# A change to a kernel

A Trainium2 kernel in raw Bass. Each change is traced through the code before it is run; then its result is given, and at the end why.

## The inputs

From the reference program:

~~~python
kernel_name = 'mk_seq_postln_d2_jaxref_r8_4c3368'
~~~

The reference program's inputs, by name, type and shape:

~~~text
L0_attn_x: float32 [4, 1024, 128]
L0_attn_w_qkv: float32 [8, 16, 48]
L0_attn_w_proj: float32 [8, 16, 16]
L0_attn_b_proj: float32 [128]
L0_ffn_W_router: float32 [128, 8]
L0_ffn_b_router: float32 [8]
L0_ffn_W1: float32 [8, 128, 512]
L0_ffn_b1: float32 [8, 512]
L0_ffn_W2: float32 [8, 512, 128]
L0_ffn_b2: float32 [8, 128]
L1_attn_a: float32 [128]
L1_attn_b: float32 [128]
L1_attn_out_w: float32 [128, 128]
L1_attn_out_b: float32 [128]
L1_attn_n1_w: float32 [128]
L1_attn_n2_w: float32 [128]
L1_attn_w1_w: float32 [512, 128]
L1_attn_w1_b: float32 [512]
L1_attn_w2_w: float32 [512, 128]
L1_attn_w2_b: float32 [512]
L1_attn_w3_w: float32 [128, 512]
L1_attn_w3_b: float32 [128]
L1_ffn_wqkv: float32 [2, 128, 1536]
L1_ffn_q_scale: float32 [2, 64]
L1_ffn_k_scale: float32 [2, 64]
L1_ffn_wo: float32 [2, 512, 128]
L1_ffn_ln_g: float32 [2, 128]
L1_ffn_ln_b: float32 [2, 128]
L1_ffn_w1: float32 [2, 128, 682]
L1_ffn_b1: float32 [2, 682]
L1_ffn_w2: float32 [2, 341, 128]
L1_ffn_b2: float32 [2, 128]
~~~

## The kernel

This version passes the check below. Parts that the changes do not touch are left out, as marked.

~~~python
from contextlib import ExitStack
import numpy as np
import concourse.bass as bass
from concourse import mybir
ALU = mybir.AluOpType
ACT = mybir.ActivationFunctionType
AX = mybir.AxisListType
F32 = mybir.dt.float32
BF16 = mybir.dt.bfloat16
U32 = mybir.dt.uint32
P = 128
B, N, C = 4, 1024, 128
T = B * N
NT = T // P
NS = T // 512
TB = N // P
H0, D0, G0 = 16, 8, 8
HG = 4
NG = B * H0 // HG
# ... lines 20 to 23 left out
NE, FE = 8, 512
HE = FE // P
HID1 = 512
H1 = HID1 // P
# ... lines 28 to 35 left out
EPS = 1e-5
class Chain:
    def __init__(self, eng, sem, settled):
        self.settled = settled
        self.eng, self.sem, self.base, self.n, self.done = eng, sem, 0, 0, 0
    def loop(self, turn, per):
        self.done += self.n
        self.base, self.n, self.per = self.done + turn * per, 0, per
    def close(self, turns):
        assert self.n == self.per, (self.n, self.per)
        self.done += turns * self.per
        self.base, self.n = self.done, 0
    def link(self, ins, settle=False):
        self.n += 1
        ins.then_inc(self.sem, 1)
        self.eng.wait_ge(self.sem, self.base + self.n)
        if settle:
            self.settle()
    def settle(self):
        self.eng.nop().then_inc(self.settled, 1)
# ... lines 56 to 65 left out
def network_kernel(nc, d, out):
    ctx = ExitStack()
    with ctx:
# ... lines 69 to 72 left out
        def sb(name, shape, dt=F32, at=ctx):
            return at.enter_context(nc.sbuf_tensor(name, shape, dt))
        PS = ctx.enter_context(nc.psum_tensor("PS", [P, 8, 512], F32))
        parts_dram = nc.dram_tensor("parts_dram", [2, 3, B * P, N], BF16, kind="Internal").ap()
        max_dram = nc.dram_tensor("max_dram", [NBUF, 3, HG * N], BF16, kind="Internal").ap()
        x_tm = sb("x_tm", [P, NT, C])
        ident = sb("ident", [P, P])
        identb = sb("identb", [P, P], BF16)
        o_all = sb("o_all", [P, NG, 2, HG, HG * D0])
        neghalf = sb("neghalf", [P, 8])
# ... lines 83 to 89 left out
        cols1 = sb("cols1", [P, 4])
        a_tanh = sb("a_tanh", [P, 1])
# ... lines 92 to 94 left out
        at = ExitStack()
# ... lines 96 to 105 left out
        pre = ExitStack()
        xcm = sb("xcm", [P, T], at=pre)
        qk32 = sb("qk32", [P, 2, 2, N], at=pre)
        parts = sb("parts", [P, 2, 2, 3, N], BF16, at=pre)
        res = sb("res", [P, N], at=pre)
        pre.close()
        probs = sb("probs", [P, 2, HG, N], at=at)
        at.close()
        rt = ExitStack()
        x_cm = sb("x_cm", [P, T], at=rt)
        w_all = sb("w_all", [P, NT, NE], at=rt)
# ... lines 117 to 122 stand in the diff
        y1 = sb("y1", [P, 2, 4, C], at=pj)
        xs = sb("xs", [P, 2, 4, C], at=pj)
        xc = sb("xc", [P, 2, 512], at=pj)
        st6 = sb("st6", [P, 2, 4, 6], at=pj)
        mv = sb("mv", [P, 2, 4, 2], at=pj)
        rstd = sb("rstd", [P, 2, 4], at=pj)
        lg = sb("lg", [P, 2, 4, NE], at=pj)
        v8 = sb("v8", [P, 2, 4, 8], at=pj)
        ix8 = sb("ix8", [P, 2, 4, 8], U32, at=pj)
        ixf = sb("ixf", [P, 2, 4, 2], at=pj)
        gap = sb("gap", [P, 2, 4], at=pj)
        e2 = sb("e2", [P, 2, 4], at=pj)
        wpair = sb("wpair", [P, 2, 3, 4], at=pj)
        hot = sb("hot", [P, 2, 2, 4, NE], at=pj)
        wts = sb("wts", [P, 2, 4, NE], at=pj)
# ... lines 138 to 165 stand in the diff
        n_all = o_all[:].rearrange("p g a t c -> p (g a t c)")
        wl = sb("wl", [P, L2, 3 * INNER], at=lo)
        wo = sb("wo", [P, L2, PAIRS, C], at=lo)
        ff1 = sb("ff1", [P, L2, 2, HF * P], at=lo)
        ff2 = sb("ff2", [P, L2, HF, C], at=lo)
        ffb1 = sb("ffb1", [P, L2, 2, HF], at=lo)
        ffb2 = sb("ffb2", [P, L2, C], at=lo)
# ... lines 173 to 177 left out
        yl = sb("yl", [P, 2, 4, C], at=lo)
        xl = sb("xl", [P, 2, 4, C], at=lo)
# ... lines 180 to 205 left out
        (const_ready, blocks_zeroed, weights_loaded, x_loaded) = \
            sems("const_ready blocks_zeroed weights_loaded x_loaded")
# ... lines 208 to 214 left out
        (ost_ready, oT_done, ocm_ready, proj_done, sum_ready, var_ready, rstd_ready, x1_ready, x1T_done) = \
            sems("ost_ready oT_done ocm_ready proj_done sum_ready var_ready rstd_ready x1_ready x1T_done")
        (xc_ready, route_done, gap_ready, e2_ready, wts_ready, wT_done, wT_ready, b2_done, acc_ready) = \
            sems("xc_ready route_done gap_ready e2_ready wts_ready wT_done wT_ready b2_done acc_ready")
        (cm_ready, experts_loaded, out_stored) = \
            sems("cm_ready experts_loaded out_stored")
# ... lines 221 to 223 left out
        (up_done, relu_done, down_done, moe_added) = \
            sems("up_done relu_done down_done moe_added")
        (mid_loaded, yin_ready, var2_ready, rstd2_ready, xr_ready, xrT_done, u_ready, scanned, ssm_done) = \
            sems("mid_loaded yin_ready var2_ready rstd2_ready xr_ready xrT_done u_ready scanned ssm_done")
        (x3_done, xrT2_done, xn_ready, z_ready, tanh_ready) = \
# ... lines 229 to 245 left out
        parts_stored = [[sem(f"parts_stored{b}_{w}") for w in "qk"] for b in range(B)]
# ... lines 247 to 249 left out
        RING, VALUES = 5, 3
        BODY_USES = len(ring_uses(True, True, True))
        NFULL = NG - 4
        WEIGHTS = 16 * (2 * G0 + 7)
# ... lines 254 to 273 left out
        def norm_stats(dve, ch, src, st, mvx, h, ready, square=None):
            for t in range(4):
                ins = dve.bn_stats(st[:, h, t, :], src[:, t, :])
            ch.link(ins, settle=True)
            for t in range(4):
                ins = dve.bn_aggr(mvx[:, h, t, :], st[:, h, t, :])
            if square is not None:
                ch.link(ins)
                ch.link(dve.tensor_tensor(square[:, h, :], mvx[:, h, :, 0], mvx[:, h, :, 0], ALU.mult))
                ins = dve.tensor_tensor(mvx[:, h, :, 1], mvx[:, h, :, 1], square[:, h, :], ALU.add)
            ins.then_inc(ready, 1)
        def rstds(pool, ch, pairs, base, ready, done, mvx, r):
            def pair(i):
                ch.loop(i, 2)
                for h in range(2):
                    pool.wait_ge(ready, base + i * 2 + h + 1)
                    ch.settle()
                    ch.link(pool.tensor_scalar(r[:, h, :], mvx[:, h, :, 1], EPS, None, ALU.add))
                    pool.tensor_tensor(r[:, h, :], r[:, h, :], neghalf[:, 0:4], ALU.pow).then_inc(done, 1)
            with pool.Fori(0, pairs) as i:
                pair(i)
            ch.close(pairs)
        def turn4(pe, bank, src, done):
            for t in range(4):
                mm = pe.transpose(PS[:, bank, t * P:(t + 1) * P], src(t), ident[:])
            mm.then_inc(done, 1)
        def four(bank):
            return PS[:, bank, :].rearrange("p (t c) -> p t c", t=4)
        def every4(row):
# ... lines 303 to 308 stand in the diff
                tile(b, 1, None if last else (b + 1, 0))
            with eng.Fori(0, B - 1) as b:
                if ch is not None:
                    ch.loop(b, 2 * per)
                both(b, False)
            if ch is not None:
                ch.close(B - 1)
            both(B - 1, True)
        NORMED = 3
        def tile_steps(eng, step, ch=None, per=0):
            for i in range(4):
                step(i, i, True, i >= 1, i >= 2)
            with eng.Fori(0, NT // 4 - 2) as it:
                if ch is not None:
                    ch.loop(it, 4 * per)
# ... lines 324 to 329 left out
        def settle(eng):
            eng.nop().then_inc(act_settled, 1)
        def wait(eng, what, value):
            if not isinstance(value, int) or value > 0:
                eng.wait_ge(what, value)
        block = ctx.enter_context(nc.Block())
        @block.sync
        def _(sp):
            for b in range(B):
                sp.dma_start(xcm[:, b * N:(b + 1) * N], d["x_cm"][:, b * N:(b + 1) * N]).then_inc(xcm_loaded[b], 16)
                if b == 0:
                    sp.wait_ge(blocks_zeroed, 2)
                    for g in range(G0):
                        c = C // G0
                        sp.dma_start(wq_bd[g * c:(g + 1) * c, 3 * g * c:3 * (g + 1) * c], d["w_qkv"][g])\
                          .then_inc(weights_loaded, 16)
                        sp.dma_start(wp_bd[g * c:(g + 1) * c, g * c:(g + 1) * c], d["w_proj"][g])\
                          .then_inc(weights_loaded, 16)
            sp.dma_start(x_tm[:], d["x_tm"]).then_inc(x_loaded, 16)
            sp.dma_start(bp_row[:], d["b_proj"].partition_broadcast(P)).then_inc(weights_loaded, 16)
            sp.dma_start(wr[:], d["w_router"]).then_inc(weights_loaded, 16)
            sp.dma_start(br_row[:], d["b_router"].partition_broadcast(P)).then_inc(weights_loaded, 16)
            sp.dma_start(b2s[:], d["moe_b2"]).then_inc(weights_loaded, 16)
            sp.dma_start(b1c[:], d["moe_b1"]).then_inc(weights_loaded, 16)
            sp.dma_start(cols1[:], d["cols1"]).then_inc(weights_loaded, 16)
            sp.dma_start(iota8[:], d["iota8"].partition_broadcast(P)).then_inc(weights_loaded, 16)
            for b in range(B):
                for w in range(2):
                    sp.wait_ge(split, 8 * b + 4 * w + 4)
                    sp.dma_start(parts_dram[w, :, b * P:(b + 1) * P, :].rearrange("s r t -> r s t"),
                                 parts[:, b % 2, w, :, :]).then_inc(parts_stored[b][w], 16)
            for stored in parts_stored:
                for one in stored:
                    sp.wait_ge(one, 16)
            sp.wait_ge(rows_filled, 3)
            def load_stack(g, u):
                for i in range(3):
                    for j in range(3):
                        r = (3 * i + j) * D0
                        for dst, w, part in ((qst, 0, i), (kst, 1, j)):
                            src = parts_dram[w, part, bass.ds(g * (HG * D0), HG * D0), :]\
                                .rearrange("(h d) t -> d h t", d=D0)
                            sp.dma_start(dst[r:r + D0, u, :, :], src).then_inc(stack_loaded[u], 16)
            def turn_max(it, u, used):
                sp.wait_ge(ring_used, used)
                sp.dma_start(max_dram[u].rearrange("s (r t) -> (s r) t", t=P), mT[:]).then_inc(max_stored, 16)
                sp.wait_ge(max_stored, 16 * (it * NBUF + u) + 16)
                sp.dma_start(qst[ZROWS:SROWS, u, :, :], max_dram[u].rearrange("s (h t) -> s h t", h=HG))\
# ... lines 378 to 381 left out
            def body(it, u, used, phase, nxt, aft):
                if aft:
                    it2, u2 = later(it, u, 2)
                    sp.wait_ge(st_ready, (it * NBUF + u) * (2 * HG * TB) + 1)
                    load_stack(it2 * NBUF + u2, u2)
                if nxt:
                    it1, u1 = later(it, u, 1)
                    turn_max(it1, u1, used + 32 + 16 * aft + 1)
            attention_bodies(sp, body)
            sp.wait_ge(out_norm, 2 * NG + 1)
# ... lines 392 to 398 stand in the diff
                sp.dma_start(dst, src).then_inc(mid_loaded, 16)
            sp.wait_ge(z_added, NS + 1)
            for dst, src in ((wl[:], d["wqkv"]), (wo[:], d["wo"]), (ff1[:], d["ff1"]), (ff2[:], d["ff2"]), (ffb1[:], d["ffb1"]),
                             (ffb2[:], d["ffb2"].partition_broadcast(P)), (lgb[:], d["lgb"]), (mask[:], d["mask"]),
                             (rot[:], d["rot"]), (qks[:], d["qks"].partition_broadcast(P))):
                sp.dma_start(dst, src).then_inc(late_loaded, 16)
            sp.wait_ge(kept, LNS + NS)
            sp.dma_start(out, x_tm[:]).then_inc(out_stored, 16)
            sp.wait_ge(out_stored, 16)
        @block.gpsimd
        def _(pool):
# ... lines 410 to 416 left out
            pool.memset(neghalf[:], -0.5).then_inc(const_ready, 1)
# ... lines 418 to 420 left out
                                   pattern=[[-1, P]], channel_multiplier=1).then_inc(const_ready, 1)
            ch.link(pool.memset(vaug[:], 0.0))
            ch.link(pool.memset(vaug[:, :, :, :, D0:D0 + 1], 1.0))
            pool.nop().then_inc(vaug_filled, 1)
            ch.link(pool.memset(qst[64:ZROWS, :, :, :].bitcast(F32), 0.0))
            pool.nop().then_inc(rows_filled, 1)
# ... lines 427 to 443 stand in the diff
            pool.nop().then_inc(late_filled, 1)
            for l in range(L2):
                def step(i, r, proj, scores, output):
                    n, u = l * NT + i, r % 2
                    if proj:
                        pool.wait_ge(qpart_ready, n + 1)
                        wait(pool, qT_done, n)
                        pool.tensor_tensor(qkr[:, 0, :], prod[:, 0, 0, :], prod[:, 0, 1, :], ALU.add).then_inc(q_rot, 1)
                        pool.wait_ge(kpart_ready, n + 1)
                        ch.link(pool.tensor_tensor(ksum[:], prod[:, 1, 0, :], prod[:, 1, 1, :], ALU.add))
                        pool.wait_ge(ssq_ready, 2 * n + 1)
                        ch.settle()
# ... lines 456 to 468 left out
                        pool.tensor_tensor(rqk[:, u, 0, :], rin[:, 0, :],
                                           neghalf[:, 0:1].broadcast_to([P, H2]), ALU.pow).then_inc(rqk_ready, 1)
# ... lines 471 to 474 left out
        def _(act):
# ... lines 476 to 501 left out
            act.wait_ge(split, 8 * B)
# ... lines 503 to 518 left out
            def prepare(k, b, h):
                n = b * 2 + h
                if k == 0:
                    act.wait_ge(oT_done, n + 1)
                    act.activation(ocm[:, h, :], PS[:, TURNS, :], ACT.Copy).then_inc(ocm_ready, 1)
                if k == 2:
                    act.wait_ge(x1T_done, n + 1)
                    act.activation(xc[:, h, :], PS[:, TURNS, :], ACT.Copy).then_inc(xc_ready, 1)
                    act.activation(x_cm[:, bass.ds(b * N + h * 512, 512)], PS[:, TURNS, :], ACT.Copy)\
                       .then_inc(cm_ready, 1)
                if k == 3:
                    act.wait_ge(gap_ready, n + 1)
                    act.activation(e2[:, h, :], gap[:, h, :], ACT.Exp).then_inc(e2_ready, 1)
                if k == 4:
                    act.wait_ge(wT_done, n + 1)
                    act.activation(wT[:, h, :], PS[0:NE, TURNS, :], ACT.Copy).then_inc(wT_ready, 1)
# ... lines 535 to 541 stand in the diff
                    for t in range(HE):
# ... lines 543 to 561 stand in the diff
                    act.wait_ge(gate_done, i * H1 + t + 1)
                    act.activation(sg[:, t % 2, :], PS[:, t % 2, :], ACT.Silu, bias=gu_b[:, 1, t:t + 1])\
                       .then_inc(silu_done, 1)
            act.wait_ge(z_added, NS + 1)
            def to_shifted(b, h, base):
                act.wait_ge(xlT_done, base + b * 2 + h + 1 + 1)
                settle(act)
                act.activation(h_all[0:64, b, h * 512:h * 512 + 512], PS[0:64, 4 * h, :], ACT.Copy)
                act.activation(h_all[64:P, b, h * 512 + 1:h * 512 + 513], PS[64:P, 4 * h, :], ACT.Copy)\
                   .then_inc(h_ready, 1)
            with act.Fori(0, B) as b:
                for h in range(2):
                    act.wait_ge(xlT_done, b * 2 + 1)
                    settle(act)
# ... lines 576 to 580 left out
            def keep_tile(i, u):
                at = (i % TB) * P
                act.activation(hs[:, u, :], h_all[:, i // TB, bass.ds(at, P)], ACT.Copy).then_inc(hs_ready, 1)
            for l in range(L2):
                act.wait_ge(h_ready, (l + 1) * NS + 1)
                def step(i, r, proj, scores, output):
# ... lines 587 to 595 left out
                    if proj:
                        wait(act, ssq_ready, 2 * n)
                        for k, done in enumerate((qp_done, kp_done)):
                            act.wait_ge(done, n + 1)
# ... lines 600 to 602 left out
                        act.activation(vring[:, r, :], PS[:, 2, :], ACT.Copy).then_inc(v_kept, 1)
# ... lines 604 to 648 left out
        def _(pe):
# ... lines 650 to 653 left out
            for b in range(B):
                pe.wait_ge(xcm_loaded[b], 16)
                for w, (done, evac) in enumerate(((q_done, q_evac), (k_done, k_evac))):
                    if b:
                        pe.wait_ge(evac, b)
                    for t in range(2):
                        mm = pe.matmul(PS[:, 2 * w + t, :], wq_bd[:, w * C:(w + 1) * C],
# ... lines 661 to 664 left out
                for t in range(TB):
                    mm = pe.matmul(PS[:, 4 + t // 4, (t % 4) * P:(t % 4 + 1) * P],
# ... lines 667 to 676 left out
            def max_unit(it, u, i):
# ... lines 678 to 680 left out
                bank = ring_slot()
# ... lines 682 to 684 left out
            def max_turn(it, u):
                pe.wait_ge(maxsplit, (it * NBUF + u) * 5 + 5)
                bank = ring_slot()
# ... lines 688 to 698 left out
            def value_unit(it, u, kt, half):
# ... lines 700 to 705 left out
                for h in range(HG):
                    mm = pe.matmul(PS[32 * h:32 * h + 32, VALUES + half, :], vaug[:, u, kt, h, :],
# ... lines 708 to 710 left out
            def out_turn(it, u, half):
                pe.wait_ge(o_evac, (it * NBUF + u) * 2 + half + 1 + 1)
                bank = ring_slot()
                for t in range(4):
                    mm = pe.transpose(PS[:, bank, t * P:(t + 1) * P],
# ... lines 716 to 746 left out
            def prepare(k, b, h):
                n = b * 2 + h
                if k == 0:
                    pe.wait_ge(ost_ready, n + 1)
                    turn4(pe, TURNS, lambda t: ost[:, h, t, :], oT_done)
                if k == 1:
                    pe.wait_ge(ocm_ready, n + 1)
                    wait(pe, acc_ready, n)
                    for t in range(4):
                        mm = pe.matmul(PS[:, PRODUCTS, t * P:(t + 1) * P], ocm[:, h, t * P:(t + 1) * P],
                                       wp_bd[:], start=True, stop=True)
                    mm.then_inc(proj_done, 1)
                if k == 2:
                    pe.wait_ge(x1_ready, n + 1)
                    turn4(pe, TURNS, lambda t: xs[:, h, t, :], x1T_done)
                if k == 3:
                    pe.wait_ge(xc_ready, n + 1)
                    for t in range(4):
                        mm = pe.matmul(PS[:, PRODUCTS, t * NE:(t + 1) * NE], xc[:, h, t * P:(t + 1) * P],
                                       wr[:], start=True, stop=True)
                    mm.then_inc(route_done, 1)
                if k == 4:
                    pe.wait_ge(wts_ready, n + 1)
                    pe.wait_ge(cm_ready, n + 1)
                    for t in range(4):
                        mm = pe.transpose(PS[0:NE, TURNS, t * P:(t + 1) * P], wts[:, h, t, :], ident[:])
                    mm.then_inc(wT_done, 1)
                if k == 5:
                    pe.wait_ge(wT_ready, n + 1)
                    for t in range(4):
                        mm = pe.matmul(PS[:, PRODUCTS, t * P:(t + 1) * P], wT[:, h, t * P:(t + 1) * P],
                                       b2s[:], start=True, stop=True)
                    mm.then_inc(b2_done, 1)
            pe.wait_ge(out_norm, 2 * NG + 1)
            for k in range(STEPS):
# ... lines 782 to 789 stand in the diff
                        pe.matmul(PS[:, t, :], w1s[:, e, t * P:(t + 1) * P], x_cm[:, bass.ds(i * 512, 512)],
                                  start=True, stop=True).then_inc(up_done, 1)
                def down(e):
                    m = i * NE + e
                    pe.wait_ge(relu_done, m * HE + 2 * HE)
                    pe.wait_ge(moe_added, m + 1)
                    for t in range(4):
                        for k in range(HE):
                            mm = pe.matmul(PS[:, 4 + e % 2, t * P:(t + 1) * P], hid[:, e % 2, k, t * P:(t + 1) * P],
                                           w2s[:, e, k, :], start=(k == 0), stop=(k == HE - 1))
                    mm.then_inc(down_done, 1)
                up(0)
# ... lines 802 to 828 stand in the diff
                for t in range(H1):
                    pe.wait_ge(gate_done, i * H1 + t + 1)
                    for w, done, bank in ((wg, g_done, 0), (wu, u_done, 2)):
                        pe.matmul(PS[:, bank + t % 2, :], w[:, t * P:(t + 1) * P], x_n[:, bass.ds(i * 512, 512)],
                                  start=True, stop=True).then_inc(done, 1)
                pe.wait_ge(gate_done, i * H1 + H1 + 2)
                wait(pe, z_added, i + 1)
                for t in range(4):
                    for k in range(H1):
                        mm = pe.matmul(PS[:, 4, t * P:(t + 1) * P], hm[:, k, t * P:(t + 1) * P], w3[:, k, :],
                                       start=(k == 0), stop=(k == H1 - 1))
                mm.then_inc(mlp_done, 1)
            pe.wait_ge(late_loaded, 16 * 10)
            def turned_inputs(src, ready, base):
                with pe.Fori(0, B) as b:
                    for h in range(2):
                        pe.wait_ge(ready, base + b * 2 + h + 1)
# ... lines 846 to 848 left out
            pe.wait_ge(h_ready, NS + 1)
            for l in range(L2):
                def step(i, r, proj, scores, output):
# ... lines 852 to 860 left out
                    if proj:
                        pe.wait_ge(hs_ready, n + 1)
                        for k, (done, free) in enumerate(((qp_done, qpart_ready), (kp_done, kpart_ready),
# ... lines 864 to 867 left out
                            pe.matmul(PS[:, k, :], hs[:, u, :], wl[:, l, k * INNER:(k + 1) * INNER],
                                      start=True, stop=True).then_inc(done, 1)
                    def half_scores(c):
# ... lines 871 to 873 left out
                        for h in range(4 * c, 4 * c + 4):
                            to = PS[:, 3 + h % 4 // 2, (h % 2) * 192:(h % 2) * 192 + 192]
                            pe.matmul(to, identb[:], mask[:, (i - 1) % TB, :], start=True, stop=False)
                            mm = pe.matmul(to, qz[:, h // 2, h % 2, :], kwin[:, w, h // 2, 64:256],
                                           start=False, stop=True)
                        mm.then_inc(sc_done, 1)
# ... lines 880 to 892 left out
                    def values(c):
# ... lines 894 to 897 left out
                        for chunk in range(2):
                            v = vring[:, (r + 1 + chunk) % 4, :]
                            for k in range(2):
                                h = 2 * c + k
                                mm = pe.matmul(PS[64 * k:64 * k + 64, 7, c * P:(c + 1) * P], v[:, h * DH:(h + 1) * DH],
# ... lines 903 to 918 left out
                    if output:
                        pe.wait_ge(oTs_ready, m + 1)
                        for c in range(PAIRS):
                            mm = pe.matmul(PS[:, 7, 0:C], oT[:, c, :], wo[:, l, c, :], start=(c == 0),
# ... lines 923 to 939 left out
                def forward(b, h, after):
# ... lines 941 to 954 left out
                    for t in range(4):
                        for k in range(HF):
                            mm = pe.matmul(PS[:, 4, t * P:(t + 1) * P], hf[:, k, t * P:(t + 1) * P], ff2[:, l, k, :],
# ... lines 958 to 966 left out
        def _(dve):
# ... lines 968 to 1018 left out
            def body(it, u, used, phase, nxt, aft):
# ... lines 1020 to 1024 left out
                for n, (what, i) in enumerate(ring_uses(nxt, aft, True)):
                    bank = ring_bank(phase + n)
# ... lines 1027 to 1049 left out
            def prepare(k, b, h):
                n = b * 2 + h
                if k == 0:
                    src = o_all[:, bass.ds(b * HG, HG), h, :, :].rearrange("p g t c -> p t g c")
                    dve.tensor_scalar(ost[:, h, :, :].rearrange("p t (g c) -> p t g c", g=HG), src, 1.0, None,
                                      ALU.mult).then_inc(ost_ready, 1)
                if k == 1:
# ... lines 1057 to 1065 left out
                    ins.then_inc(var_ready, 1)
                    dve.wait_ge(rstd_ready, n + 1)
# ... lines 1068 to 1071 left out
                if k == 3:
# ... lines 1073 to 1078 left out
                    dve.tensor_tensor(gap[:, h, :], v8[:, h, :, 1], v8[:, h, :, 0], ALU.subtract).then_inc(gap_ready, 1)
# ... lines 1080 to 1087 left out
                    for j in range(2):
                        ins = dve.tensor_tensor(hot[:, h, j, :, :], iota8[:].unsqueeze(1).broadcast_to([P, 4, NE]),
                                                ixf[:, h, :, j:j + 1].broadcast_to([P, 4, NE]), ALU.is_equal)
                    ch.link(ins)
                    for j in range(2):
                        ins = dve.tensor_tensor(hot[:, h, j, :, :], hot[:, h, j, :, :],
                                                wpair[:, h, j, :].unsqueeze(2).broadcast_to([P, 4, NE]), ALU.mult)
                    ch.link(ins)
                    ch.link(dve.tensor_tensor(wts[:, h, :, :], hot[:, h, 0, :, :], hot[:, h, 1, :, :], ALU.add))
                    dve.tensor_copy(w_all[:, bass.ds(b * TB + h * 4, 4), :], wts[:, h, :, :]).then_inc(wts_ready, 1)
                if k == 5:
                    dve.wait_ge(b2_done, n + 1)
                    dve.tensor_tensor(x_tm[:, bass.ds(b * TB + h * 4, 4), :], four(PRODUCTS), xs[:, h, :, :], ALU.add)\
                       .then_inc(acc_ready, 1)
            PREP_LINKS = 3 + 4 + 6
# ... lines 1103 to 1113 stand in the diff
                    dve.wait_ge(moe_added, m + 2)
                    for t in range(4):
                        x = x_tm[:, i * 4 + t, :]
                        ins = dve.scalar_tensor_tensor(out=x, in0=PS[:, 4 + e % 2, t * P:(t + 1) * P],
# ... lines 1118 to 1172 stand in the diff
                    dve.wait_ge(u_done, i * H1 + t + 1)
                    dve.wait_ge(silu_done, i * H1 + t + 1)
                    dve.wait_ge(mlp_done, i + 1)
                    dve.scalar_tensor_tensor(out=hm[:, t, :], in0=PS[:, 2 + t % 2, :], scalar=gu_b[:, 0, t:t + 1],
                                             in1=sg[:, t % 2, :], op0=ALU.add, op1=ALU.mult).then_inc(gate_done, 1)
                dve.wait_ge(mlp_done, i + 2)
                x = x_tm[:, bass.ds(i * 4, 4), :]
                dve.tensor_tensor(x, four(4), x, ALU.add).then_inc(z_added, 1)
            dve.wait_ge(z_added, NS + 1)
            ch.link(dve.memset(h_all[64:P, :, 0:1], 0.0))
            with dve.Fori(0, B) as b:
                ch.loop(b, 2)
# ... lines 1185 to 1202 left out
            for l in range(L2):
# ... lines 1204 to 1211 left out
                def step(i, r, proj, scores, output):
                    n, u = l * NT + i, r % 2
                    j, m, w = n - 1, n - 2, 1 - u
                    def parts(k, ready, rotated):
# ... lines 1216 to 1225 left out
                        ins.then_inc(ready, 1)
                    def squares(k):
                        dve.tensor_reduce(ssq[:, u, k, :], sqb[:, k, :].rearrange("p (h c) -> p h c", h=H2),
                                          AX.X, ALU.add).then_inc(ssq_ready, 1)
# ... lines 1230 to 1354 left out
    return mask, np.ascontiguousarray(rot.astype(f)), np.arange(NE, dtype=f)
# ... lines 1356 to 1408 left out
~~~

## The check

Each version is built for the chip and then run in the instruction-level simulator with its race detector on. The run must end, and the outputs must be finite and agree with the reference within bounds. A version can fail by a data race, a semaphore race, a deadlock, NaN or inf, wrong values, a read of memory that it has not written, or a refusal by the build. The simulator fills memory that was never written with NaN and refuses most reads of bytes that still belong to an earlier tile.

## Change 1, to the kernel above

~~~diff
--- before.py
+++ after.py
@@ -117,6 +117,26 @@
         w1s = sb("w1s", [P, NE, FE], at=rt)
         w2s = sb("w2s", [P, NE, HE, C], at=rt)
         hid = sb("hid", [P, 2, HE, 512], at=rt)
+        x_n = o_all[:].rearrange("p g a t c -> p (g a t c)")
+        ow = sb("ow", [P, C], at=rt)
+        ob_row = sb("ob_row", [P, C], at=rt)
+        w3b_row = sb("w3b_row", [P, C], at=rt)
+        wu = sb("wu", [P, HID1], at=rt)
+        wg = sb("wg", [P, HID1], at=rt)
+        w3 = sb("w3", [P, H1, C], at=rt)
+        gu_b = sb("gu_b", [P, 2, H1], at=rt)
+        yin = sb("yin", [P, 2, 4, C], at=rt)
+        x2 = sb("x2", [P, 2, 4, C], at=rt)
+        x3 = sb("x3", [P, 2, 4, C], at=rt)
+        xr = sb("xr", [P, 2, 4, C], at=rt)
+        st6d = sb("st6d", [P, 2, 4, 6], at=rt)
+        mvd = sb("mvd", [P, 2, 4, 2], at=rt)
+        sqd = sb("sqd", [P, 2, 4], at=rt)
+        rsd = sb("rsd", [P, 2, 4], at=rt)
+        u_cm = sb("u_cm", [P, N], at=rt)
+        y_cm = sb("y_cm", [P, N], at=rt)
+        sg = sb("sg", [P, 2, 512], at=rt)
+        hm = sb("hm", [P, H1, 512], at=rt)
         pj = ExitStack()
         ost = sb("ost", [P, 2, 4, C], at=pj)
         ocm = sb("ocm", [P, 2, 512], at=pj)
@@ -138,28 +158,6 @@
         wT = sb("wT", [NE, 2, 512], at=pj)
         pj.close()
         rt.close()
-        dd = ExitStack()
-        x_n = sb("x_n", [P, T], at=dd)
-        ow = sb("ow", [P, C], at=dd)
-        ob_row = sb("ob_row", [P, C], at=dd)
-        w3b_row = sb("w3b_row", [P, C], at=dd)
-        wu = sb("wu", [P, HID1], at=dd)
-        wg = sb("wg", [P, HID1], at=dd)
-        w3 = sb("w3", [P, H1, C], at=dd)
-        gu_b = sb("gu_b", [P, 2, H1], at=dd)
-        yin = sb("yin", [P, 2, 4, C], at=dd)
-        x2 = sb("x2", [P, 2, 4, C], at=dd)
-        x3 = sb("x3", [P, 2, 4, C], at=dd)
-        xr = sb("xr", [P, 2, 4, C], at=dd)
-        st6d = sb("st6d", [P, 2, 4, 6], at=dd)
-        mvd = sb("mvd", [P, 2, 4, 2], at=dd)
-        sqd = sb("sqd", [P, 2, 4], at=dd)
-        rsd = sb("rsd", [P, 2, 4], at=dd)
-        u_cm = sb("u_cm", [P, N], at=dd)
-        y_cm = sb("y_cm", [P, N], at=dd)
-        sg = sb("sg", [P, 2, 512], at=dd)
-        hm = sb("hm", [P, H1, 512], at=dd)
-        dd.close()
         lo = ExitStack()
         x5 = sb("x5", [P, NT, C], at=lo)
         h_all = sb("h_all", [P, B, N + 1], at=lo)
@@ -303,6 +301,18 @@
             return row.unsqueeze(1).broadcast_to([P, 4, C])
         STEPS, TURNS, PRODUCTS = 6, 6, 7
         STEP_AFTER = {0: 0, 1: 1, 3: 2, 4: 3, 6: 4, 7: 5}
+        def expert_tiles(eng, tile, ch=None, per=0):
+            def both(b, before, last):
+                tile(b, 0, (b, 1), before)
+                tile(b, 1, None if last else (b + 1, 0), before)
+            both(0, None, False)
+            with eng.Fori(0, B - 2) as it:
+                if ch is not None:
+                    ch.loop(it, per)
+                both(it + 1, it, False)
+            if ch is not None:
+                ch.close(B - 2)
+            both(B - 1, B - 2, True)
         def wide_tiles(eng, tile, ch=None, per=0):
             def both(b, last):
                 tile(b, 0, (b, 1))
@@ -392,7 +402,6 @@
             for e in range(NE):
                 sp.dma_start(w1s[:, e, :], d["moe_w1"][:, e, :]).then_inc(experts_loaded, 16)
                 sp.dma_start(w2s[:, e, :, :], d["moe_w2"][:, e, :, :]).then_inc(experts_loaded, 16)
-            sp.wait_ge(moe_added, NS * NE + 2)
             for dst, src in ((ow[:], d["out_w"]), (ob_row[:], d["out_b"].partition_broadcast(P)),
                              (w3b_row[:], d["w3_b"].partition_broadcast(P)), (wu[:], d["w1_w"]), (wg[:], d["w2_w"]),
                              (w3[:], d["w3_w"]), (gu_b[:], d["gu_b"])):
@@ -427,17 +436,25 @@
             ch.link(pool.memset(kst[64:ZROWS, :, :, :].bitcast(F32), 0.0))
             pool.nop().then_inc(rows_filled, 1)
             pool.memset(kst[ZROWS:SROWS, :, :, :], 1.0).then_inc(rows_filled, 1)
-            PERB = 2
-            with pool.Fori(0, B) as b:
-                ch.loop(b, PERB)
-                for h in range(2):
-                    pool.wait_ge(var_ready, b * 2 + h + 1)
-                    ch.settle()
-                    ch.link(pool.tensor_scalar(rstd[:, h, :], mv[:, h, :, 1], EPS, None, ALU.add))
-                    pool.tensor_tensor(rstd[:, h, :], rstd[:, h, :], neghalf[:, 0:4], ALU.pow)\
-                        .then_inc(rstd_ready, 1)
-            ch.close(B)
-            rstds(pool, ch, 3 * B, 0, var2_ready, rstd2_ready, mvd, rsd)
+            def rstd_of(ready, done, count, mvx, r, h):
+                pool.wait_ge(ready, count)
+                ch.settle()
+                ch.link(pool.tensor_scalar(r[:, h, :], mvx[:, h, :, 1], EPS, None, ALU.add))
+                pool.tensor_tensor(r[:, h, :], r[:, h, :], neghalf[:, 0:4], ALU.pow).then_inc(done, 1)
+            def ssm_rstds(b, norms):
+                for k in norms:
+                    for h in range(2):
+                        rstd_of(var2_ready, rstd2_ready, b * 6 + 2 * k + h + 1, mvd, rsd, h)
+            def beside_experts(b, h, after, before):
+                if before is not None and h == 0:
+                    ssm_rstds(before, (0, 1))
+                if after is not None:
+                    rstd_of(var_ready, rstd_ready, after[0] * 2 + after[1] + 1, mv, rstd, after[1])
+                if before is not None and h == 0:
+                    ssm_rstds(before, (2,))
+            rstd_of(var_ready, rstd_ready, 1, mv, rstd, 0)
+            expert_tiles(pool, beside_experts, ch, 2 + 6)
+            ssm_rstds(B - 1, (0, 1, 2))
             rstds(pool, ch, B, 0, var3_ready, rstd3_ready, mvl, rsl)
             for t in (qz, kwin, pbuf, vring):
                 ch.link(pool.memset(t[:], 0.0))
@@ -535,7 +552,16 @@
             for k in range(STEPS):
                 prepare(k, 0, 0)
             act.nop().then_inc(relu_done, HE)
-            def experts(b, h, after):
+            act.wait_ge(weights_loaded, WEIGHTS)
+            act.activation(a_tanh[:], cols1[:, 0:1], ACT.Tanh).then_inc(tanh_ready, 1)
+            def ssm_input(b):
+                act.wait_ge(moe_added, (b + 1) * (2 * NE) + 2)
+                for h in range(2):
+                    act.wait_ge(z_ready, b * 2 + 1)
+                    settle(act)
+                    act.activation(yin[:, h, :, :], x_tm[:, bass.ds(b * TB + h * 4, 4), :], ACT.Copy)\
+                       .then_inc(yin_ready, 1)
+            def experts(b, h, after, before):
                 for e in range(NE):
                     m = (b * 2 + h) * NE + e
                     act.wait_ge(down_done, m + 1)
@@ -543,19 +569,14 @@
                         act.wait_ge(up_done, m * HE + t + 1)
                         act.activation(hid[:, e % 2, t, :], PS[:, t, :], ACT.Relu,
                                        bias=b1c[:, e * HE + t:e * HE + t + 1]).then_inc(relu_done, 1)
+                    if e == 0 and h == 0 and before is not None:
+                        ssm_input(before)
                     if after is not None and e - 1 in STEP_AFTER:
                         prepare(STEP_AFTER[e - 1], *after)
                 if after is not None:
                     prepare(STEP_AFTER[NE - 1], *after)
-            wide_tiles(act, experts)
-            act.wait_ge(moe_added, NS * NE + 2)
-            act.activation(a_tanh[:], cols1[:, 0:1], ACT.Tanh).then_inc(tanh_ready, 1)
-            with act.Fori(0, B) as b:
-                for h in range(2):
-                    act.wait_ge(z_ready, b * 2 + 1)
-                    settle(act)
-                    act.activation(yin[:, h, :, :], x_tm[:, bass.ds(b * TB + h * 4, 4), :], ACT.Copy)\
-                       .then_inc(yin_ready, 1)
+            expert_tiles(act, experts)
+            ssm_input(B - 1)
             with act.Fori(0, NS) as i:
                 for t in range(H1):
                     act.wait_ge(g_done, i * H1 + t + 1)
@@ -782,8 +803,44 @@
                 prepare(k, 0, 0)
             pe.nop().then_inc(down_done, 2)
             pe.wait_ge(experts_loaded, 16 * 2 * NE)
-            def experts(b, h, after):
+            pe.wait_ge(mid_loaded, 16 * 7)
+            def ssm(k, b):
+                for h in range(2):
+                    bank = TURNS + h
+                    if k == 0:
+                        pe.wait_ge(xr_ready, b * 4 + h + 1)
+                        turn4(pe, bank, lambda t: xr[:, h, t, :], xrT_done)
+                    if k == 1:
+                        pe.wait_ge(scanned, b + 1)
+                        for t in range(4):
+                            mm = pe.matmul(PS[:, bank, t * P:(t + 1) * P],
+                                           y_cm[:, h * 512 + t * P:h * 512 + (t + 1) * P], ow[:], start=True, stop=True)
+                        mm.then_inc(ssm_done, 1)
+                    if k == 2:
+                        pe.wait_ge(xr_ready, b * 4 + 2 + h + 1)
+                        turn4(pe, bank, lambda t: xr[:, h, t, :], xrT2_done)
+            def experts(b, h, after, before):
                 i = b * 2 + h
+                def between(slot):
+                    n = None if after is None else after[0] * 2 + after[1]
+                    if before is not None and slot == 2:
+                        pe.wait_ge(acc_ready, i + 1)
+                        if n is not None:
+                            pe.wait_ge(var_ready, n + 1)
+                        ssm(0 if h == 0 else 2, before)
+                    if before is not None and slot == 5 and h == 0:
+                        pe.wait_ge(cm_ready, n + 1)
+                        pe.wait_ge(gap_ready, n + 1)
+                        ssm(1, before)
+                    if after is not None and slot in STEP_AFTER:
+                        if before is not None and slot == 3:
+                            if h == 0:
+                                pe.wait_ge(scanned, before + 1)
+                            else:
+                                pe.wait_ge(xn_ready, before * 2 + 2)
+                        if before is not None and slot == 6 and h == 0:
+                            pe.wait_ge(var2_ready, before * 6 + 6)
+                        prepare(STEP_AFTER[slot], *after)
                 def up(e):
                     for t in range(HE):
                         pe.wait_ge(relu_done, (i * NE + e) * HE + t + 1)
@@ -802,27 +859,13 @@
                 for e in range(1, NE):
                     up(e)
                     down(e - 1)
-                    if after is not None and e - 1 in STEP_AFTER:
-                        prepare(STEP_AFTER[e - 1], *after)
+                    between(e - 1)
                 down(NE - 1)
-                if after is not None:
-                    prepare(STEP_AFTER[NE - 1], *after)
-            wide_tiles(pe, experts)
-            pe.wait_ge(mid_loaded, 16 * 7)
-            with pe.Fori(0, B) as b:
-                for h in range(2):
-                    pe.wait_ge(xr_ready, b * 4 + h + 1)
-                    turn4(pe, 4 * h, lambda t: xr[:, h, t, :], xrT_done)
-                pe.wait_ge(scanned, b + 1)
-                for h in range(2):
-                    for t in range(4):
-                        mm = pe.matmul(PS[:, 4 * h + 1, t * P:(t + 1) * P], y_cm[:, h * 512 + t * P:h * 512 + (t + 1) * P],
-                                       ow[:], start=True, stop=True)
-                    mm.then_inc(ssm_done, 1)
-                for h in range(2):
-                    pe.wait_ge(xr_ready, b * 4 + 2 + h + 1)
-                    turn4(pe, 4 * h + 2, lambda t: xr[:, h, t, :], xrT2_done)
-                pe.wait_ge(xn_ready, b * 2 + 2)
+                between(NE - 1)
+            expert_tiles(pe, experts)
+            for k in range(3):
+                ssm(k, B - 1)
+            pe.wait_ge(xn_ready, NS)
             pe.wait_ge(z_ready, NS + 1)
             pe.nop().then_inc(mlp_done, 1)
             with pe.Fori(0, NS) as i:
@@ -1103,11 +1146,62 @@
             for k in range(STEPS):
                 prepare(k, 0, 0)
             dve.nop().then_inc(moe_added, 2)
-            def experts(b, h, after):
+            dve.wait_ge(mid_loaded, 16 * 7)
+            dve.wait_ge(tanh_ready, 1)
+            SSM_LINKS = 23
+            def ssm(k, b):
+                if k == 0:
+                    dve.wait_ge(z_ready, b * 2 + 1)
+                    for h in range(2):
+                        dve.wait_ge(yin_ready, b * 2 + h + 1)
+                        norm_stats(dve, ch, yin[:, h, :, :], st6d, mvd, h, var2_ready)
+                    for h in range(2):
+                        dve.wait_ge(rstd2_ready, b * 6 + h + 1)
+                        for t in range(4):
+                            ins = dve.tensor_scalar(x2[:, h, t, :], yin[:, h, t, :], mvd[:, h, t, 0:1],
+                                                    rsd[:, h, t:t + 1], ALU.subtract, ALU.mult)
+                        ch.link(ins)
+                        norm_stats(dve, ch, x2[:, h, :, :], st6d, mvd, h, var2_ready, sqd)
+                    for h in range(2):
+                        dve.wait_ge(rstd2_ready, b * 6 + 2 + h + 1)
+                        for t in range(4):
+                            ins = dve.tensor_scalar(xr[:, h, t, :], x2[:, h, t, :], rsd[:, h, t:t + 1], None, ALU.mult)
+                        ins.then_inc(xr_ready, 1)
+                if k == 1:
+                    for h in range(2):
+                        dve.wait_ge(xrT_done, b * 2 + h + 1)
+                        ins = dve.tensor_scalar(u_cm[:, h * 512:h * 512 + 512], PS[:, TURNS + h, :], cols1[:, 2:3], cols1[:, 1:2],
+                                                ALU.mult, ALU.mult)
+                    ch.link(ins)
+                    dve.tensor_tensor_scan(y_cm[:], a_tanh[:].broadcast_to([P, N]), u_cm[:], 0.0, ALU.mult, ALU.add)\
+                       .then_inc(scanned, 1)
+                if k == 2:
+                    for h in range(2):
+                        dve.wait_ge(ssm_done, b * 2 + h + 1)
+                        ch.link(dve.tensor_tensor(x3[:, h, :, :], four(TURNS + h), x2[:, h, :, :], ALU.add))
+                        ch.link(dve.tensor_tensor(x3[:, h, :, :], x3[:, h, :, :], every4(ob_row[:]), ALU.add))
+                        norm_stats(dve, ch, x3[:, h, :, :], st6d, mvd, h, var2_ready, sqd)
+                    for h in range(2):
+                        dve.wait_ge(rstd2_ready, b * 6 + 4 + h + 1)
+                        for t in range(4):
+                            ins = dve.tensor_scalar(xr[:, h, t, :], x3[:, h, t, :], rsd[:, h, t:t + 1], None, ALU.mult)
+                        ins.then_inc(xr_ready, 1)
+                    for h in range(2):
+                        ch.link(dve.tensor_tensor(x2[:, h, :, :], x2[:, h, :, :], x3[:, h, :, :], ALU.add))
+                        dve.tensor_tensor(x_tm[:, bass.ds(b * TB + h * 4, 4), :], x2[:, h, :, :], every4(w3b_row[:]), ALU.add)\
+                           .then_inc(z_ready, 1)
+                if k == 3:
+                    for h in range(2):
+                        dve.wait_ge(xrT2_done, b * 2 + h + 1)
+                        dve.tensor_scalar(x_n[:, bass.ds(b * N + h * 512, 512)], PS[:, TURNS + h, :], cols1[:, 3:4], None,
+                                          ALU.mult).then_inc(xn_ready, 1)
+            def experts(b, h, after, before):
                 i = b * 2 + h
                 dve.wait_ge(acc_ready, i + 1)
                 if after is not None:
                     prepare(0, *after)
+                if before is not None and h == 0:
+                    ssm(0, before)
                 for e in range(NE):
                     m = i * NE + e
                     dve.wait_ge(down_done, m + 3)
@@ -1118,55 +1212,16 @@
                                                        scalar=w_all[:, i * 4 + t, e:e + 1], in1=x,
                                                        op0=ALU.mult, op1=ALU.add)
                     ins.then_inc(moe_added, 1)
+                    if before is not None and e in (2, 5):
+                        if h == 0:
+                            ssm(1 if e == 2 else 2, before)
+                        elif e == 2:
+                            ssm(3, before)
                     if after is not None and e and e in STEP_AFTER:
                         prepare(STEP_AFTER[e], *after)
-            wide_tiles(dve, experts, ch, PREP_LINKS)
-            dve.wait_ge(mid_loaded, 16 * 7)
-            dve.wait_ge(tanh_ready, 1)
-            with dve.Fori(0, B) as b:
-                ch.loop(b, 23)
-                for h in range(2):
-                    dve.wait_ge(yin_ready, b * 2 + h + 1)
-                    norm_stats(dve, ch, yin[:, h, :, :], st6d, mvd, h, var2_ready)
-                for h in range(2):
-                    dve.wait_ge(rstd2_ready, b * 6 + h + 1)
-                    for t in range(4):
-                        ins = dve.tensor_scalar(x2[:, h, t, :], yin[:, h, t, :], mvd[:, h, t, 0:1],
-                                                rsd[:, h, t:t + 1], ALU.subtract, ALU.mult)
-                    ch.link(ins)
-                    norm_stats(dve, ch, x2[:, h, :, :], st6d, mvd, h, var2_ready, sqd)
-                for h in range(2):
-                    dve.wait_ge(rstd2_ready, b * 6 + 2 + h + 1)
-                    for t in range(4):
-                        ins = dve.tensor_scalar(xr[:, h, t, :], x2[:, h, t, :], rsd[:, h, t:t + 1], None, ALU.mult)
-                    ins.then_inc(xr_ready, 1)
-                for h in range(2):
-                    dve.wait_ge(xrT_done, b * 2 + h + 1)
-                    ins = dve.tensor_scalar(u_cm[:, h * 512:h * 512 + 512], PS[:, 4 * h, :], cols1[:, 2:3], cols1[:, 1:2],
-                                            ALU.mult, ALU.mult)
-                ch.link(ins)
-                dve.tensor_tensor_scan(y_cm[:], a_tanh[:].broadcast_to([P, N]), u_cm[:], 0.0, ALU.mult, ALU.add)\
-                   .then_inc(scanned, 1)
-                for h in range(2):
-                    dve.wait_ge(ssm_done, b * 2 + h + 1)
-                    ch.link(dve.tensor_tensor(x3[:, h, :, :], four(4 * h + 1), x2[:, h, :, :], ALU.add))
-                    ch.link(dve.tensor_tensor(x3[:, h, :, :], x3[:, h, :, :], every4(ob_row[:]), ALU.add))
-                    norm_stats(dve, ch, x3[:, h, :, :], st6d, mvd, h, var2_ready, sqd)
-                for h in range(2):
-                    dve.wait_ge(rstd2_ready, b * 6 + 4 + h + 1)
-                    for t in range(4):
-                        ins = dve.tensor_scalar(xr[:, h, t, :], x3[:, h, t, :], rsd[:, h, t:t + 1], None, ALU.mult)
-                    ins.then_inc(xr_ready, 1)
-                for h in range(2):
-                    ch.link(dve.tensor_tensor(x2[:, h, :, :], x2[:, h, :, :], x3[:, h, :, :], ALU.add))
-                    dve.tensor_tensor(x_tm[:, bass.ds(b * TB + h * 4, 4), :], x2[:, h, :, :], every4(w3b_row[:]), ALU.add)\
-                       .then_inc(z_ready, 1)
-                for h in range(2):
-                    dve.wait_ge(xrT2_done, b * 2 + h + 1)
-                    dve.tensor_scalar(x_n[:, bass.ds(b * N + h * 512, 512)], PS[:, 4 * h + 2, :], cols1[:, 3:4], None,
-                                      ALU.mult).then_inc(xn_ready, 1)
-                dve.wait_ge(z_ready, b * 2 + 2 + 1)
-            ch.close(B)
+            expert_tiles(dve, experts, ch, 2 * PREP_LINKS + SSM_LINKS)
+            for k in range(4):
+                ssm(k, B - 1)
             dve.nop().then_inc(gate_done, 2)
             with dve.Fori(0, NS) as i:
                 for t in range(H1):
~~~

### Trace

1. The hunks in order.
   - Allocation: the `dd` buffers move into `rt`, before `pj`. `x_n` becomes a view of `o_all`.
   - `expert_tiles` is added: batch 0, a `Fori` of B-2 turns, then the last batch, each tile given `before`.
   - SP loses `wait_ge(moe_added, NS * NE + 2)` ahead of the 7 mid loads.
   - Pool mixes `var_ready` and `var2_ready` work.
   - ACT moves tanh ahead and adds `ssm_input`.
   - PE adds `ssm(k, b)` on banks 6 and 7 plus waits in `between`.
   - DVE splits the SSM body into `ssm(0..3)`, placed at e=2 and e=5.

2. Does everything fit? `rt` had x_cm 16384, w_all 1024, w1s 16384, w2s 16384, hid 16384 = 66560 B. The moved buffers are 1536+4096+2048+32+16384+320+8192+4096+8192 = 44896 B. `pj` is about 26.6 KB and the persistent buffers about 37 KB from what is printed. The sum is near 175 KB, against about 208 KB usable in the Trainium skill's SBUF page. It is not close.

3. Do the mid loads hit live bytes? `dd` used to overlay `rt`; now nothing in `rt` or `pj` shares its bytes. Attention buffers do underlie it, and SP still passes `sp.wait_ge(out_norm, 2 * NG + 1)` first, the gate that w1s uses. Late buffers are loaded after `z_added` reaches NS+1, so the lifetime closes there too.

4. Does `x_n` destroy unread `o_all`? One group has 2·4·32 = 256 columns, so batch b is columns 1024b to 1024b+1023, exactly `b * N`. `ssm(3, b)` writes it in tile (b+1, 1). `prepare(0, b, h)` read it one batch earlier, and `prepare(0)` in that tile reads batch b+2. The old read precedes ost_ready, oT_done, ocm_ready and proj_done, which DVE consumed. The view has 4096 columns = T.

5. Chain counts on DVE. `ssm(0)`: 2 plain links, then 2·(1+3) = 8, so 10. `ssm(1)`: 1. `ssm(2)`: 2·(2+3)+2 = 12. `ssm(3)`: 0. Sum 23 = `SSM_LINKS`; with 2·13 the turn is 49, as passed to `expert_tiles`. Pool: h=0 gives 4+1+2 = 7, h=1 gives 1, total 8 = `2 + 6`. Both asserts in `close` hold.

6. Semaphore values. `ssm_input(b)` waits `moe_added` at 16(b+1)+2: 18 for b=0, 34 for b=1, 66 for b=3; DVE supplies 2+16 per batch, so 66 is the exact total. `z_ready` is awaited at 2b+1, and PE wants NS+1 = 9 from 8 printed increments. The extra one is in unprinted lines. The removed DVE loop waited for 3 after two increments, so it must come before that loop. No changed line supplies or removes it.
   Pool order is var2 counts 6b+1..4, then var_ready, then 6b+5..6. DVE produces them as `ssm(0)`, `prepare(1)` at e=1, `ssm(2)` at e=5. The orders match.

7. Does tile (1,0), before=0, deadlock? ACT does the e=0 relus, then `ssm_input(0)`, needing moe_added 18; DVE reached that in the previous tile, whose relus ACT had finished. DVE gets yin, and Pool answers rstd2 1..4. DVE emits xr and goes on to e=1, where `prepare(1)` needs proj_done from PE slot 1, already issued. PE slot 2 waits acc_ready 3 and var_ready 4, both reachable, then transposes.
   DVE e=2 runs `ssm(1)` and gives scanned 1, which lets PE pass slot 3. Slot 4 gives route_done; slot 5 waits cm_ready and gap_ready, both produced from steps 2 and 3, and issues `ssm(1)`. DVE e=5 takes ssm_done and gives var2 5 and 6; PE slot 6 waits for 6. Each dependency points to something earlier.
   A middle turn, tile (2,0), is the same with before=1. Slot 5 uses n, and every h=0 tile has an `after`, so n is never None.

8. Banks 6 and 7 in an h=0 tile. Slot 2 overwrites bank 6, last read by ACT for ocm, and bank 7, last read by DVE for the projection. `pe.wait_ge(var_ready, n + 1)` follows both, since proj_done followed ocm_ready. The lines that read the projection are left out, but var_ready ends the statistics built on it. `acc_ready i+1` covers the earlier bank 7 read.
   Slot 3 overwrites bank 6 after `scanned`, which follows the linked u_cm reads of both banks. Slot 5 follows cm_ready (the second ACT read of bank 6) and gap_ready (after the router logits). Slot 6 follows `var2_ready` 6·before+6, behind the linked x3 reads of both halves. Slot 7 uses bank 7 afterwards.

9. In an h=1 tile: slot 0 reuses bank 6 after wT_ready, awaited by step 5. Slot 2 repeats the two waits; slot 3 waits `xn_ready` 2·before+2 before `prepare(2)`. Experts use banks 0 to 5 only.

10. The last tile (3,1) has `after` None, so slot 3 has no xn_ready wait. Can the tail `ssm(0, 3)` overwrite banks 6 and 7 while DVE still reads them for `ssm(3, 2)`? PE first waits `xr_ready` 13. DVE raises 13 in `ssm(0, 3)`, after those reads in its queue, after expert multiplies with `moe_added` waits, and after linked statistics. The Trainium skill's tensor engine page gives VectorE as strict FIFO, and its Vector page says a held-back next op starts only after the pipe empties. The kernel already depends on such order where four xr ops carry one increment. Ordered, by the thinnest line here.

11. Buffer reuse under the new placement.
   - yin: ACT waits z_ready 2b+1, after the x2 ops that read the old yin.
   - x_tm of `before`: ACT reads it after moe_added; DVE writes z after yin_ready.
   - x2: `dve.wait_ge(z_ready, b * 2 + 1)` replaces the removed end-of-turn wait.
   - xr: xrT_done is awaited in `ssm(1)` before `ssm(2)` writes it, and xrT2_done in `ssm(3)` before the next `ssm(0)`.
   - y_cm: ssm_done was awaited before the next scan.
   - mvd, st6d, rsd: each new write follows the matching rstd2 wait or a later var2.

12. Removed waits and first reads. PE and DVE both wait mid_loaded 112 before the experts, so `ow`, `ob_row` and `w3b_row` are in place. ACT waits WEIGHTS before `cols1`; DVE waits tanh_ready, which also carries cols1. ACT reads gu_b only after g_done from PE, which saw mid_loaded. The per-turn PE xn_ready wait becomes `NS` = 8 before x_n is read; it also follows the last moe reads of banks 4 and 5, since `ssm(3, 3)` comes later on DVE.

13. Operands are legal: DVE reads one PSUM tensor per op, PE writes fp32 to one bank, and Pool stays in SBUF. Arithmetic is unchanged. No fault was found. The riskiest access is the tail `ssm(0, 3)` write of banks 6 and 7, closed by `pe.wait_ge(xr_ready, b * 4 + h + 1)` with DVE order. The forecast is that the version passes.

Verdict before the run: it passes the check (chance of passing: 84 in 100).

### Result

The version passed the check.

## Why change 1 passed

A near version failed with a data race:

~~~text
RaceCondition: Single-core race (core 0)
WRITE(ow) without proper synchronization with prior op READ(ost) which is PE instruction #3265, but this WRITE is only synchronized with PE instructions through #3264. The current op is SDMA packets on HWDGE queue of SP (qSPDynamicHW) engines 0,1,2,3,4,5,6,7,8,9,10,11,12,13,14,15 (#372 on engine 0).
Prior Instruction I-8484 :  PE Matmult wait:S[ost_ready]>=1 out=[dt.float32@PS_set+3072:[[4096, 128], [1, 128]]] in=[dt.float32@ident_set:[[128, 128], [1, 128]], dt.float32@ost_set:[[1024, 128], [1, 128]]] start_tensor_calc=True stop_tensor_calc=True is_transpose=True tile_size=(128, 128) tile_position=(0, 0) 
[cut]
~~~

From that version to this one:

~~~diff
--- before.py
+++ after.py
@@ -118,4 +118,24 @@
         w2s = sb("w2s", [P, NE, HE, C], at=rt)
         hid = sb("hid", [P, 2, HE, 512], at=rt)
+        x_n = o_all[:].rearrange("p g a t c -> p (g a t c)")
+        ow = sb("ow", [P, C], at=rt)
+        ob_row = sb("ob_row", [P, C], at=rt)
+        w3b_row = sb("w3b_row", [P, C], at=rt)
+        wu = sb("wu", [P, HID1], at=rt)
+        wg = sb("wg", [P, HID1], at=rt)
+        w3 = sb("w3", [P, H1, C], at=rt)
+        gu_b = sb("gu_b", [P, 2, H1], at=rt)
+        yin = sb("yin", [P, 2, 4, C], at=rt)
+        x2 = sb("x2", [P, 2, 4, C], at=rt)
+        x3 = sb("x3", [P, 2, 4, C], at=rt)
+        xr = sb("xr", [P, 2, 4, C], at=rt)
+        st6d = sb("st6d", [P, 2, 4, 6], at=rt)
+        mvd = sb("mvd", [P, 2, 4, 2], at=rt)
+        sqd = sb("sqd", [P, 2, 4], at=rt)
+        rsd = sb("rsd", [P, 2, 4], at=rt)
+        u_cm = sb("u_cm", [P, N], at=rt)
+        y_cm = sb("y_cm", [P, N], at=rt)
+        sg = sb("sg", [P, 2, 512], at=rt)
+        hm = sb("hm", [P, H1, 512], at=rt)
         pj = ExitStack()
         ost = sb("ost", [P, 2, 4, C], at=pj)
@@ -138,24 +158,4 @@
         wT = sb("wT", [NE, 2, 512], at=pj)
         pj.close()
-        x_n = o_all[:].rearrange("p g a t c -> p (g a t c)")
-        ow = sb("ow", [P, C], at=rt)
-        ob_row = sb("ob_row", [P, C], at=rt)
-        w3b_row = sb("w3b_row", [P, C], at=rt)
-        wu = sb("wu", [P, HID1], at=rt)
-        wg = sb("wg", [P, HID1], at=rt)
-        w3 = sb("w3", [P, H1, C], at=rt)
-        gu_b = sb("gu_b", [P, 2, H1], at=rt)
-        yin = sb("yin", [P, 2, 4, C], at=rt)
-        x2 = sb("x2", [P, 2, 4, C], at=rt)
-        x3 = sb("x3", [P, 2, 4, C], at=rt)
-        xr = sb("xr", [P, 2, 4, C], at=rt)
-        st6d = sb("st6d", [P, 2, 4, 6], at=rt)
-        mvd = sb("mvd", [P, 2, 4, 2], at=rt)
-        sqd = sb("sqd", [P, 2, 4], at=rt)
-        rsd = sb("rsd", [P, 2, 4], at=rt)
-        u_cm = sb("u_cm", [P, N], at=rt)
-        y_cm = sb("y_cm", [P, N], at=rt)
-        sg = sb("sg", [P, 2, 512], at=rt)
-        hm = sb("hm", [P, H1, 512], at=rt)
         rt.close()
         lo = ExitStack()
~~~

The riskiest edit is the removal of `sp.wait_ge(moe_added, NS * NE + 2)`. It held the seven mid loads until `moe_added` reached 66, when the experts had ended. There `ow` in `dd` could lie over `rt` bytes (`dd` held 61280 B, less than the 66560 B of `rt` below `pj`).

SP is now held before those loads only by gates such as `sp.wait_ge(out_norm, 2 * NG + 1)`, passed before the first `prepare` finishes. The loads therefore need bytes that no expert or preparation buffer uses. Opening `ow` to `hm` in `rt` before `pj = ExitStack()` gives that: `ost` and the rest of `pj` are placed above them.

The near version differs only in opening the same buffers after `pj.close()`. `ow` then began where `ost`, the first `pj` buffer, began. The message names that pair: the SP queue writes `ow` while PE #3265, a transpose that waited for `ost_ready` >= 1 and writes PSUM offset 3072 (bank 6), reads `ost`. The write was ordered with PE only through #3264. The rule is from the code and message: buffers from a closed stack may share bytes with later ones, and their uses must then be ordered, here by semaphores. The other `pj` overlaps would likely race too; not run.

The trace in hindsight. The forecast was right. Step 3 decided it: "nothing in `rt` or `pj` shares its bytes", with the `out_norm` gate for the attention buffers below. Step 1 has a slip: it places all of `ssm(0..3)` on DVE at e=2 and e=5, but `ssm(0)` runs before the expert loop, as step 7 has it. Step 4 has one too: "read it one batch earlier" fits h=1 only, read in tile (b,0); h=0 is read in tile (b-1,1), or before the tiles for b=0. Both reads still precede the write in tile (b+1,1). The recounts hold: 44896 and 66560 bytes, 23 and 49 links, 8 Pool links, 66, and `xr_ready` 13. Step 6 rests on an unprinted extra `z_ready` increment, and step 8 on left-out projection reads. The pass settles both for the simulator, along with step 10's order; it does not settle them for the chip.

To carry over. When a wait before a load is removed so that the load can run beside earlier work, check where in the `ExitStack` order its destination is opened: it must share no bytes with buffers that are still read, and opening it after their scope closes does not ensure that.
